# A change to a kernel

A Trainium2 kernel in raw Bass. Each change is traced through the code before it is run; then its result is given, and at the end why.

## The inputs

From the reference program:

~~~python
kernel_name = 'mk_decoder_preln_d1_seqx_r4_ae3bd0'
~~~

The reference program's inputs, by name, type and shape:

~~~text
x: float32 [8, 256, 256]
ctx_1024: float32 [8, 77, 256]
mask_BxSxS2_bk1: bool [8, 256, 77]
L0_attn_W_q: float32 [256, 256]
L0_attn_W_k: float32 [256, 256]
L0_attn_W_v: float32 [256, 256]
L0_attn_W_o: float32 [256, 256]
L0_xattn_W_Q: float32 [256, 1024]
L0_xattn_W_K: float32 [256, 1024]
L0_xattn_W_V: float32 [256, 1024]
L0_xattn_W_O: float32 [1024, 256]
L0_ffn_W_fc: float32 [1024, 256]
L0_ffn_b_fc: float32 [1024]
L0_ffn_A_fc: float32 [16, 256]
L0_ffn_B_fc: float32 [1024, 16]
L0_ffn_W_proj: float32 [256, 1024]
L0_ffn_b_proj: float32 [256]
L0_ffn_A_proj: float32 [16, 1024]
L0_ffn_B_proj: float32 [256, 16]
~~~

## The kernel

This version passes the check below. Parts that the changes do not touch are left out, as marked.

~~~python
from contextlib import ExitStack
import numpy as np
import concourse.bass as bass
from concourse import mybir
P = 128
F32 = mybir.dt.float32
F32R = mybir.dt.float32r
BF16 = mybir.dt.bfloat16
U8 = mybir.dt.uint8
# ... lines 10 to 20 stand in the diff
    NB, T, D = x.shape
    QT = T // P
    KD = D // P
    H = 16
    DH = D // H
    HH = H // 2
# ... lines 27 to 31 left out
    R = Afc.shape[1]
    F = wfcT.shape[1]
    FM = F // P
    PAIR = 2 * S2
    W = 256
    STK = 3 * DH
    SX = STK + 2
    SCALE = float(DH) ** -0.5
    XSCALE = float(DX) ** -0.5
    with ExitStack() as ctx:
        def sb(name, shape, dt=F32):
            return ctx.enter_context(nc.sbuf_tensor(name, shape, dt))
        def sem(name):
            return ctx.enter_context(nc.semaphore(name))
        bank = ctx.enter_context(nc.psum_tensor("banks", [P, 8, 512], F32))
        def halves(b, w=W):
            return bank[:, b, :].rearrange("p (a n) -> p a n", n=w)
        ident = sb("ident", [P, P])
        ident_bf = sb("ident_bf", [P, P], BF16)
        causal_qk = sb("causal_qk", [P, 2, P], BF16)
# ... lines 52 to 57 left out
        KW = (XM - 1) * PAIR + W
        low_shapes = {"wqkv": [P, KD, 3 * D], "wo": [P, KD, D], "wq2": [P, KD, XD], "wo2": [P, XM, D],
                      "wfc": [P, KD, F], "wpj": [P, FM, D], "q2": [P, XM, T], "k2": [P, KW]}
        with ExitStack() as before:
            raws, raws_hi = ({name: before.enter_context(nc.sbuf_tensor(name + part, [P, int(np.prod(shape[1:]))], F32))
                              for name, shape in low_shapes.items()} for part in ("_raw", "_raw_hi"))
# ... lines 64 to 77 left out
        attn = sb("attn", [P, QT, D])
        attn_s = [v[:] for v in pair("attn", [P, KD, T])]
        rc_a = sb("rc_a", [P, QT, H])
        q_stack = sb("q_stack", [P, HH, T], F32R)
        k_stack = sb("k_stack", [P, HH, T], F32R)
        v_aug = sb("v_aug", [P, QT, H, 32])
# ... lines 84 to 90 stand in the diff
        x2 = sb("x2", [P, QT, D])
        st_b = sb("st_b", [P, QT, 6])
        mv_b = sb("mv_b", [P, QT, 2])
        rs_b = sb("rs_b", [P, QT, 1])
        xbT = pair("xbT", [P, KD, T])
        hid = q2
# ... lines 97 to 99 left out
        mask_bf = sb("mask_bf", [P, QT, 2, S2], BF16)
# ... lines 101 to 114 left out
        NS = NB * S2
# ... lines 116 to 129 left out
        wmax = sb("wmax", [P, 2, 2])
# ... lines 131 to 133 left out
        rot_dram = nc.dram_tensor("rot_dram", [2, 2, 2, P, T], F32, kind="Internal").ap()
        v2_dram = nc.dram_tensor("v2_dram", [NS, XD], F32, kind="Internal").ap()
        block = ctx.enter_context(nc.Block())
        trig_ld, const_ld, const_ok, k2_zero = sem("trig_ld"), sem("const_ld"), sem("const_ok"), sem("k2_zero")
        weights = ("qkv", "ctx", "wk", "wv", "wo", "fc", "pj", "wo2", "wq")
        w_ld = [sem(f"{w}_ld") for w in weights]
        w_hi = [sem(f"{w}_hi") for w in weights]
        w_lo = [sem(f"{w}_lo") for w in weights]
        kx_ps, kx_ok, kx_st = sem("kx_ps"), sem("kx_ok"), [sem(f"kx_st{g}") for g in range(2)]
        vx_ps, vx_ok, vx_st = sem("vx_ps"), sem("vx_ok"), sem("vx_st")
# ... lines 144 to 150 stand in the diff
        lna_st, lna_mv, lna_rs, xn_a_ok = sem("lna_st"), sem("lna_mv"), sem("lna_rs"), sem("xn_a_ok")
        xaT_ps, xaT_hi, xaT_lo = sem("xaT_ps"), sem("xaT_hi"), sem("xaT_lo")
        qk_ps, v_ps, v_ok = sem("qk_ps"), sem("v_ps"), sem("v_ok")
        trig, rot_ok, rot_hi, rot_lo = sem("trig"), sem("rot_ok"), sem("rot_hi"), sem("rot_lo")
        rot_st, stack_ld = sem("rot_st"), sem("stack_ld")
        shift_ld = [sem("shift_ld0"), sem("shift_ld1")]
        s_ps, s_max = sem("s_ps"), sem("s_max")
        m_split, mT_ps, mT_ok = sem("m_split"), sem("mT_ps"), sem("mT_ok")
        st_ps, p_ok, pv_ps, causal_ok = sem("st_ps"), sem("p_ok"), sem("pv_ps"), sem("causal_ok")
        u_ok, ut_ps, rca_ok, att_ok = sem("u_ok"), sem("ut_ps"), sem("rca_ok"), sem("att_ok")
        atT_ps, att_hi, att_lo = sem("atT_ps"), sem("att_hi"), sem("att_lo")
        lna_ve, lnb_ve = sem("lna_ve"), sem("lnb_ve")
        o_ps, x1_ok = sem("o_ps"), sem("x1_ok")
        lnb_st, lnb_mv, lnb_rs, xn_b_ok = sem("lnb_st"), sem("lnb_mv"), sem("lnb_rs"), sem("xn_b_ok")
        xbT_ps, xbT_hi, xbT_lo = sem("xbT_ps"), sem("xbT_hi"), sem("xbT_lo")
        mask_ld, mask_ok, k2_ld, v2_ld = sem("mask_ld"), sem("mask_ok"), sem("k2_ld"), sem("v2_ld")
        k2_hi, k2_lo = sem("k2_hi"), sem("k2_lo")
        q2_ps, q2_hi, q2_lo = sem("q2_ps"), sem("q2_hi"), sem("q2_lo")
        s2_ps, mx2_ok, sub_ok, e2_ok = sem("s2_ps"), sem("mx2_ok"), sem("sub_ok"), sem("e2_ok")
        sm2_ok, rc2_ok, nrm_ok = sem("sm2_ok"), sem("rc2_ok"), sem("nrm_ok")
        t2_ps, p2T_ok, c2_ps, c2_hi, c2_lo = (sem(n) for n in ("t2_ps", "p2T_ok", "c2_ps", "c2_hi", "c2_lo"))
        o2_ps, x2_ok, x2b_ok = sem("o2_ps"), sem("x2_ok"), sem("x2b_ok")
        fc_ps, gl_ok, hid_hi, hid_lo = sem("fc_ps"), sem("gl_ok"), sem("hid_hi"), sem("hid_lo")
        y_ps, y_ok, y_st = sem("y_ps"), sem("y_ok"), sem("y_st")
        def score_bank(h):
            return (h if h < 10 else h + 1) % 3
        MAX_BANKS = (1, 2)
        def shifted_bank(a, g):
# ... lines 179 to 184 stand in the diff
                for i in range(2, NB - 2):
                    step(i, i - 1, i + 1, i + 2)
                step(NB - 2, NB - 3, NB - 1, None)
                step(NB - 1, NB - 2, None, None)
                drain(NB - 1)
            return run
        STACK_DMAS = 16
        QKV_W, CTX_W, WK_W, WV_W, WO_W, FC_W, PJ_W, WO2_W, WQ_W = range(9)
# ... lines 193 to 196 left out
        def own_keys(v):
            return [v[64 * p:64 * p + DX, 0:XM * PAIR].rearrange("p (m a s) -> p m a s", a=2, s=S2)[:, :, p, :]
# ... lines 199 to 202 left out
        def load_raw(eng, k, *views):
            for dst, src in views:
                eng.dma_start(dst, src).then_inc(w_ld[k], 16)
        def tiles(k, n):
            return raw_of[k].rearrange("p (k n) -> p k n", n=n)
        def rows(w):
            return w.rearrange("(k p) n -> p k n", p=P)
        @block.sync
        def _(sp):
            def first_input():
                sp.dma_start(x_in[:], x[0].rearrange("(q p) d -> p q d", p=P)).then_inc(x_ld, 16)
            def weight(k):
                if k == QKV_W:
                    load_raw(sp, k, *[(tiles(k, 3 * D)[:, :, j * D:(j + 1) * D], rows(w))
                                      for j, w in enumerate((wqT, wkT, wvT))])
                elif k == FC_W:
                    sp.wait_ge(vx_ps, 2 * VT)
                    load_raw(sp, k, (tiles(k, F), rows(wfcT)))
                else:
                    source, n = {CTX_W: (ctxT, NS), WK_W: (wK, XD), WV_W: (wV, XD), WO_W: (woT, D), PJ_W: (wpjT, D),
                                 WO2_W: (wO, D), WQ_W: (wQ, XD)}[k]
                    load_raw(sp, k, (tiles(k, n), rows(source)))
# ... lines 225 to 227 left out
            def biases():
                sp.dma_start(bfc_t[:], bfc).then_inc(const_ld, 16)
                sp.dma_start(bpj_t[:], bpj.broadcast_to([P, D])).then_inc(const_ld, 16)
# ... lines 231 to 240 left out
            def store_rotated(n):
                sp.wait_ge(stack_ld, 16 * STACK_DMAS * n)
                sp.sem_inc(waited_sp, 1)
                for w in range(2):
                    for piece, done in ((0, rot_hi), (1, rot_lo)):
                        sp.wait_ge(done, 2 * n + w + 1)
# ... lines 247 to 249 left out
            def stacks(n, half):
                if half == 0:
                    sp.wait_ge(rot_st, 16 * 4 * (n + 1))
                    sp.sem_inc(waited_sp, 1)
                if not (isinstance(n, int) and n == 0):
                    sp.wait_ge(st_ps, HH * (n - 1) + HH // 2 * (half + 1))
                    sp.sem_inc(waited_sp, 1)
                part = slice(half * HH // 2, (half + 1) * HH // 2)
                for w, (stack, pieces, one) in enumerate(((q_stack, 0, 2 * DH), (k_stack, DH, 0))):
                    rows = rot_dram[w].rearrange("c j (i g p) t -> p (c j i) g t", g=HH, p=2)
                    for p in range(2):
                        at = 64 * p + pieces
                        sp.dma_start(stack[at:at + 2 * DH, part, :].bitcast(F32),
                                     rows[p, :, part]).then_inc(stack_ld, 16)
                        at = 64 * p + one
                        sp.dma_start(stack[at:at + DH, part, :].bitcast(F32),
                                     rows[p, 0:DH, part]).then_inc(stack_ld, 16)
# ... lines 267 to 270 left out
            def shifts(a, half):
                sp.wait_ge(mT_ok, 2 * a + half + 1)
                sp.sem_inc(waited_sp, 1)
                part = slice(half * HH // 2, (half + 1) * HH // 2)
                for p in range(2):
                    sp.dma_start(q_stack[64 * p + STK:64 * p + SX, part, :].bitcast(F32),
                                 mnegT[32 * half + p * HH:32 * half + (p + 1) * HH, :].bitcast(F32)).then_inc(shift_ld[half], 16)
# ... lines 278 to 298 left out
            def first():
# ... lines 300 to 329 left out
                weight(FC_W)
# ... lines 331 to 360 left out
            elements(first, step, drain)(sp)
        @block.gpsimd
        def _(pool):
            pool.memset(ident[:], 0.0)
            pool.memset(causal_qk[:], 0.0).then_inc(const_ok, 1)
# ... lines 366 to 373 stand in the diff
            pool.memset(v_aug[:], 0.0).then_inc(const_ok, 1)
# ... lines 375 to 383 stand in the diff
                pool.memset(lora_b, 0.0).then_inc(up_zero, 1)
                pool.dma_start(lora_a, Apj).then_inc(lora_rows_ld, 16)
                pool.wait_ge(up_zero, 2)
                for group in range(4):
                    pool.dma_start(lora_b[32 * group:32 * group + R, :], BfcT).then_inc(lora_rows_ld, 16)
# ... lines 389 to 392 left out
            def clear_keys():
                pool.wait_ge(vx_ps, 2 * VT)
                for v in k2:
                    last = pool.memset(v[:].bitcast(F32), 0.0)
                last.then_inc(k2_zero, 1)
# ... lines 398 to 401 left out
            def rotate(a, w):
# ... lines 403 to 406 left out
                pool.tensor_tensor(rot[:, w, 1, :], tcos[:, 1, :], tsin[:, 0, :], ALU.add).then_inc(rot_ok, 1)
# ... lines 408 to 416 left out
            def normalise(b, g):
                pool.wait_ge(rc2_ok, 4 * b + g + 1)
                pool.tensor_tensor(sc2[g % 2], sc2[g % 2],
                                   rc2[:, g % 2].rearrange("p g a -> p g a ()").broadcast_to([P, 4, 2, S2]),
                                   ALU.mult).then_inc(nrm_ok, 1)
            def causal(a, g):
                pool.wait_ge(p_ok, HH * a + g + 1)
                pool.sem_inc(waited_pool, 1)
                n = 2 * g % 8
                for h in (n, n + 1):
                    diagonal = probs[:, h, 0:2 * P].rearrange("p (c n) -> p c n", n=P)
                    last = pool.affine_select(out=diagonal, in_=diagonal, compare_op=ALU.is_ge, fill=0.0, base=0,
                                              pattern=[[0, 2], [1, P]], channel_multiplier=-1)
                last.then_inc(causal_ok, 1)
            def residual_bias(b):
# ... lines 432 to 435 left out
                for q in range(QT):
                    last = pool.tensor_tensor(x2b[:, q, :], x2[:, q, :], bpj_t[:], ALU.add)
                last.then_inc(x2b_ok, 1)
            def store_result(b):
                pool.wait_ge(y_ok, b + 1)
                pool.dma_start(out[b].rearrange("(q p) d -> p q d", p=P), y).then_inc(y_st, 16)
            def first():
                inverse_deviation(rs_a, lna_ve, lna_rs, 0)
                rotate(0, 0)
# ... lines 445 to 451 stand in the diff
                causal(0, 1)
                store_values(0)
                causal(0, 2)
                causal(0, 3)
                store_values(1)
# ... lines 457 to 464 left out
                clear_keys()
                inverse_deviation(rs_b, lnb_ve, lnb_rs, 0)
                rotate(2, 0)
                rotate(2, 1)
                normalise(0, 0)
# ... lines 470 to 476 stand in the diff
                causal(1, 2)
                causal(1, 3)
                causal(1, 4)
                inverse_deviation(rs_a, lna_ve, lna_rs, 3)
                causal(1, 5)
# ... lines 482 to 524 left out
        def _(pe):
            def product(dst, w, x_, first, last, **kw):
                pe.matmul(dst, w[0], x_[0], start=first, stop=False, **kw)
                pe.matmul(dst, w[0], x_[1], start=False, stop=False, **kw)
                return pe.matmul(dst, w[1], x_[0], start=False, stop=last, **kw)
            def both(pr, *index):
                return [v[index] for v in pr]
            def keys(m):
# ... lines 533 to 535 left out
                for half in range(2):
                    n = 2 * m + half
                    if n >= 4:
                        pe.wait_ge(kx_ok, n - 3)
                    for k in range(KD):
                        mm = product(bank[:, 3 + n % 4, 0:HS], both(wk2, slice(None), k, slice(m * P, m * P + P)),
                                     both(ctx_s, slice(None), k, slice(half * HS, (half + 1) * HS)),
                                     k == 0, k == KD - 1)
                    mm.then_inc(kx_ps, 1)
            def values2(t):
# ... lines 546 to 548 left out
                rows = min(P, NS - t * P)
                for half in range(2):
                    n = 2 * t + half
                    if n >= 4:
                        pe.wait_ge(vx_ok, n - 3)
                    for k in range(KD):
                        mm = product(bank[0:rows, 3 + n % 4, :], both(ctx_s, slice(None), k, slice(t * P, t * P + rows)),
# ... lines 556 to 563 stand in the diff
                    pe.wait_ge(lora_add, c)
                for j in range(2):
                    m = 2 * c + j
                    mm = pe.matmul(bank[:, 7, j * D:(j + 1) * D], lora_a[:, m * P:(m + 1) * P], x2[0:R, 1, :],
                                   start=True, stop=True)
                mm.then_inc(down_ps, 1)
            def transpose_a(a):
                if isinstance(a, int) and a == 0:
                    pe.wait_ge(const_ok, 7)
# ... lines 573 to 577 left out
                for k in range(KD):
                    for q in range(QT):
                        mm = pe.transpose(bank[:, 1, k * T + q * P:k * T + (q + 1) * P],
                                          xn_a[:, q, k * P:(k + 1) * P], ident[:])
                mm.then_inc(xaT_ps, 1)
            def project(a, w):
# ... lines 584 to 590 left out
                for j in range(2):
                    for k in range(KD):
                        mm = product(halves(2 - w)[:, j, :],
                                     both(wqkv, slice(None), k, slice(w * D + j * P, w * D + (j + 1) * P)),
                                     both(xaT, slice(None), k), k == 0, k == KD - 1)
                mm.then_inc(qk_ps, 1)
            def project_v(a):
                pe.wait_ge(trig, 2 * a + 1)
                for q in range(QT):
                    for k in range(KD):
                        mm = product(halves(2)[:, q, :], both(xaT, slice(None), k, slice(q * P, (q + 1) * P)),
                                     both(wqkv, slice(None), k, slice(2 * D, 3 * D)), k == 0, k == KD - 1)
                mm.then_inc(v_ps, 1)
            def scores(a, g, rotated):
# ... lines 605 to 608 left out
                        pe.wait_ge(xbT_lo, 2 * a - 1)
                elif g == 1:
                    pe.wait_ge(v_ok, a + 1)
                    pe.wait_ge(s_max, H * a + 1)
                else:
                    pe.wait_ge(s_max, H * a + (2 * g if g == 5 else 2 * g - 1))
# ... lines 615 to 632 stand in the diff
                mm.then_inc(mT_ps, 1)
            def shifted(a, g):
                if g % 4 == 0:
# ... lines 636 to 641 stand in the diff
                for k in (1, 0):
                    for p in range(2):
                        rows = slice(64 * p, 64 * p + SX)
                        mm = pe.matmul(halves(bk + p)[:, 1 - k, k * P:T], k_stack[rows, g, k * P:(k + 1) * P],
                                       q_stack[rows, g, k * P:T], start=(k == 1), stop=(k == 0), skip_group_check=True)
                mm.then_inc(st_ps, 1)
            def weigh(a, g):
                pe.wait_ge(causal_ok, HH * a + 2 * g + 2)
# ... lines 650 to 654 left out
                dst = halves(2)[:, g % 2, :]
                for j in range(4):
                    pe.matmul(dst[32 * j:32 * j + 32, :], v_aug[:, 0, 4 * g + j, :],
                              probs[:, (4 * g + j) % 8, P:3 * P], start=True, stop=False, skip_group_check=True)
                for j in range(4):
                    mm = pe.matmul(dst[32 * j:32 * j + 32, P:T], v_aug[:, 1, 4 * g + j, :],
                                   probs[:, (4 * g + j) % 8, 0:P], start=False, stop=True, skip_group_check=True)
                mm.then_inc(pv_ps, 1)
            def turn_a(a):
                pe.wait_ge(u_ok, 2 * a + 2)
                for q in range(QT):
                    for g in range(4):
                        mm = pe.transpose(bank[:, q, g * P:(g + 1) * P], unnorm[:, g, q * P:(q + 1) * P], ident[:])
                mm.then_inc(ut_ps, 1)
            def turn_back_a(a):
                pe.wait_ge(att_ok, a + 1)
                for k in range(KD):
                    for q in range(QT):
                        mm = pe.transpose(bank[:, 0, k * T + q * P:k * T + (q + 1) * P],
                                          attn[:, q, k * P:(k + 1) * P], ident[:])
                mm.then_inc(atT_ps, 1)
            def output_a(a):
# ... lines 677 to 680 left out
                for q in range(QT):
                    for k in range(KD):
                        mm = product(halves(0)[:, q, :], both(attn_s, slice(None), k, slice(q * P, (q + 1) * P)),
                                     both(wo, slice(None), k), k == 0, k == KD - 1)
                mm.then_inc(o_ps, 1)
            def transpose_b(b, n):
                pe.wait_ge(xn_b_ok, 2 * b + n + 1)
                for k in range(KD):
                    for q in range(QT):
                        mm = pe.transpose(bank[:, 7 * n, k * T + q * P:k * T + (q + 1) * P],
                                          xn_b[:, q, k * P:(k + 1) * P], ident[:])
                mm.then_inc(xbT_ps, 1)
            def queries(b, g):
# ... lines 694 to 700 left out
                for c in range(2):
                    m = 2 * g + c
                    for k in range(KD):
                        mm = product(halves(3 + g)[:, c, :], both(wq2, slice(None), k, slice(m * P, (m + 1) * P)),
                                     both(xbT, slice(None), k), k == 0, k == KD - 1)
                mm.then_inc(q2_ps, 1)
            def scores2(b, g):
                if g == 0:
                    pe.wait_ge(q2_lo, 4 * b + 2)
                    pe.wait_ge(mask_ok, b + 1)
                    pe.wait_ge(k2_lo, 2 * b + 2)
                else:
                    pe.wait_ge(sub_ok, 4 * b + g)
# ... lines 714 to 722 stand in the diff
                                     skip_group_check=True)
                mm.then_inc(s2_ps, 1)
            def transpose2(b, g):
                pe.wait_ge(nrm_ok, 4 * b + g + 1)
                if g == 0:
                    pe.wait_ge(q2_lo, 4 * b + 4)
                else:
                    pe.wait_ge(c2_lo, 4 * b + g)
                for c in range(2):
                    for p in range(2):
                        for q in range(QT):
                            mm = pe.transpose(bank[0:S2, 5 + c, p * T + q * P:p * T + (q + 1) * P],
                                              sc2[g % 2][:, c * QT + q, p, :], ident[:])
                mm.then_inc(t2_ps, 1)
            def weigh2(b, g):
# ... lines 738 to 740 left out
                for c in range(2):
                    for j in range(4):
                        col = (2 * g + c) * P + 32 * j
                        mm = pe.matmul(halves(5)[32 * j:32 * j + 32, c, :], v2[:, col:col + 32],
                                       p2T[:, 2 * c + j // 2, :], start=True, stop=True, skip_group_check=True)
                mm.then_inc(c2_ps, 1)
            def output2(b, g):
                if g == 0:
                    pe.wait_ge(y_ok, b)
                    if isinstance(b, int) and b == 0:
                        pe.wait_ge(w_lo[WO2_W], 1)
                        pe.wait_ge(lora_add, 4)
                pe.wait_ge(c2_hi, 4 * b + g + 1)
                pe.wait_ge(c2_lo, 4 * b + g + 1)
                for c in range(2):
                    m = 2 * g + c
                    for q in range(QT):
                        mm = product(halves(7)[:, q, :], both(c2, slice(None), c, slice(q * P, (q + 1) * P)),
                                     both(wo2, slice(None), m), m == 0 and q == 0, m == XM - 1,
                                     skip_group_check=True)
                mm.then_inc(o2_ps, 1)
            def narrow(b):
# ... lines 763 to 766 left out
                for k in range(KD):
                    for piece in range(2):
                        mm = pe.matmul(bank[:, 7, 0:T], up_a[:, k, :], xbT[piece][:, k, :],
                                       start=(k == 0 and piece == 0), stop=(k == KD - 1 and piece == 1))
                mm.then_inc(up_ps, 1)
            def hidden(b, g):
                if g == 0:
# ... lines 774 to 780 stand in the diff
                    dst = halves(3 + g)[:, c, :]
                    for k in range(KD):
                        for piece in range(2):
                            pe.matmul(dst, wfc[0][:, k, m * P:(m + 1) * P], xbT[piece][:, k, :],
                                      start=(k == 0 and piece == 0), stop=False)
                    mm = pe.matmul(dst, up_b[:, m * P:(m + 1) * P], up_x[:], start=False, stop=True)
                mm.then_inc(fc_ps, 1)
            def project_down(b, g):
# ... lines 789 to 791 left out
                for c in range(2):
                    m = 2 * g + c
                    for q in range(QT):
                        mm = product(halves(7)[:, q, :], both(hid, slice(None), m, slice(q * P, (q + 1) * P)),
                                     both(wpj, slice(None), m), m == 0 and q == 0, m == FM - 1,
                                     skip_group_check=True)
                if g == 3:
                    mm.then_inc(y_ps, 1)
            def first():
                transpose_a(0)
                project(0, 0)
                project(0, 1)
                project_v(0)
                keys(0)
                transpose_a(1)
                keys(1)
                project(1, 0)
# ... lines 809 to 814 stand in the diff
                scores(0, 1, 2)
                scores(0, 2, 2)
                keys(6)
                scores(0, 3, 2)
                scores(0, 4, 2)
                transpose_max(0, 0)
# ... lines 821 to 859 left out
                scores(1, 1, 3)
                scores2(0, 1)
                scores(1, 2, 3)
                transpose2(0, 0)
                lora_down(3)
                scores(1, 3, 3)
                weigh2(0, 0)
                scores2(0, 2)
                scores(1, 4, 3)
                transpose2(0, 1)
                output2(0, 0)
                weigh2(0, 1)
                scores2(0, 3)
                transpose_max(1, 0)
                scores(1, 5, 3)
                transpose2(0, 2)
                output2(0, 1)
# ... lines 877 to 882 stand in the diff
                transpose_max(1, 1)
                output2(0, 3)
                shifted(1, 0)
                shifted(1, 1)
                shifted(1, 2)
                shifted(1, 3)
# ... lines 889 to 1029 left out
        def _(act):
            def split_hi(k):
                if k == PJ_W:
                    act.wait_ge(lora_add, 4)
# ... lines 1034 to 1037 left out
            def keys(m):
                for half in range(2):
                    n = 2 * m + half
                    act.wait_ge(kx_ps, n + 1)
                    act.activation(k_slots[m][:, half * HS:(half + 1) * HS], bank[:, 3 + n % 4, 0:HS],
                                   ACT.Copy).then_inc(kx_ok, 1)
            def values2(t):
                rows = min(P, NS - t * P)
                if t == 0:
                    act.wait_ge(kx_st[0], K_STORES[0])
                for half in range(2):
                    n = 2 * t + half
                    act.wait_ge(vx_ps, n + 1)
                    act.activation(v_stage[t][0:rows, half * 512:(half + 1) * 512], bank[0:rows, 3 + n % 4, :],
                                   ACT.Copy).then_inc(vx_ok, 1)
            def copy(dst, src, done):
                act.activation(dst, src, ACT.Copy).then_inc(done, 1)
            def xaT_part(a):
                act.wait_ge(xaT_ps, a + 1)
                act.wait_ge(v_ps, a)
                copy(xaT[0][:].rearrange("p k t -> p (k t)"), bank[:, 1, :], xaT_hi)
# ... lines 1059 to 1067 left out
            def maxima(a, half):
                act.wait_ge(mT_ps, 2 * a + half + 1)
                act.wait_ge(shift_ld[half], 16 * 2 * a)
                copy(mnegT[32 * half:32 * half + H, :], bank[0:H, MAX_BANKS[half], 0:T], mT_ok)
            def exponentials(a, g, rotated):
                act.wait_ge(st_ps, HH * a + g + 1)
# ... lines 1074 to 1079 left out
                bk = shifted_bank(a, g)[0]
                n = 2 * g % 8
                act.activation(probs[:, n:n + 2, :], bank[:, bk:bk + 2, P:4 * P], ACT.Exp,
                               scale=SCALE).then_inc(p_ok, 1)
# ... lines 1084 to 1088 left out
            def attention_hi(a):
                act.wait_ge(atT_ps, a + 1)
                copy(attn_s[0].rearrange("p k t -> p (k t)"), bank[:, 0, :], att_hi)
            def xbT_part(b, n):
                act.wait_ge(xbT_ps, 2 * b + n + 1)
                act.wait_ge(fc_ps if n == 0 else q2_ps, 4 * b + 4 * n)
                copy(xbT[0][:].rearrange("p k t -> p (k t)"), bank[:, 7 * n, :], xbT_hi)
# ... lines 1096 to 1104 left out
            def exponentials2(b, g):
                act.wait_ge(sub_ok, 4 * b + g + 1)
                act.activation(sc2[g % 2], sc2[g % 2], ACT.Exp, scale=XSCALE).then_inc(e2_ok, 1)
            def probabilities2(b, g):
# ... lines 1109 to 1113 left out
                copy(p2T.rearrange("p (c a) t -> p c (a t)", c=2), bank[0:S2, 5:7, :], p2T_ok)
# ... lines 1115 to 1118 left out
            def narrow(b):
                act.wait_ge(up_ps, b + 1)
                act.wait_ge(fc_ps, 4 * b)
                copy(up_x[:], bank[:, 7, 0:T], up_hi)
            def hidden(b, g):
# ... lines 1124 to 1131 left out
                for c in range(2):
                    m = 2 * g + c
                    last = act.activation(gl[:, g % 2, c, :], halves(3 + g)[:, c, :], ACT.Gelu,
                                          scale=wscale[:, 0:1], bias=bfc_t[:, m:m + 1])
                last.then_inc(gl_ok, 1)
# ... lines 1137 to 1306 left out
        def _(dve):
            def split_lo(k):
                dve.wait_ge(w_hi[k], 1)
                dve.tensor_tensor(split_to[k][1], raw_of[k], split_to[k][0].bitcast(F32),
                                  ALU.subtract).then_inc(w_lo[k], 1)
            def largest(n, k):
                dve.wait_ge(w_ld[k], 16)
# ... lines 1314 to 1326 stand in the diff
                    dve.tensor_scalar(w, w, ROUND, QMAX, ALU.subtract, ALU.min).then_inc(wstep[n], 1)
                elif k == FC_W:
                    dve.tensor_scalar(split_to[k][0], w, -QMAX - 1.0, None, ALU.max).then_inc(wstep[n], 1)
                else:
                    dve.tensor_scalar(w, w, -QMAX - 1.0, wscale[:, n:n + 1], ALU.max, ALU.mult).then_inc(wstep[n], 1)
            def up_weights():
                dve.wait_ge(up_zero, 1)
                dve.wait_ge(lora_ld, 16 * 2)
                for group in range(4):
                    last = dve.tensor_copy(up_a[:, :, 32 * group:32 * group + R], up_raw[:])
                last.then_inc(up_a_ok, 1)
# ... lines 1338 to 1344 stand in the diff
                dve.tensor_copy(up_b, lora_b).then_inc(up_b_ok, 1)
                dve.wait_ge(up_b_ok, 2)
                low(up_b[64:96, :], lora_b[64:96, :], up_b[64:96, :], up_b_ok)
            def narrow_lo(b):
                dve.wait_ge(up_hi, b + 1)
# ... lines 1350 to 1356 stand in the diff
            def statistics(src, st, mv, rs, sems, ve_ok, n):
                st_ok, mv_ok, rs_ok, xn_ok = sems
                for q in range(QT):
                    last = dve.bn_stats(st[:, q, :], src[:, q, :])
                last.then_inc(st_ok, 1)
                dve.wait_ge(st_ok, n + 1)
                dve.sem_inc(waited_dve, 1)
                for q in range(QT):
                    last = dve.bn_aggr(mv[:, q, :], st[:, q, :])
                last.then_inc(mv_ok, 1)
                dve.wait_ge(mv_ok, n + 1)
                dve.tensor_scalar(rs[:], mv[:, :, 1:2], EPS, None, ALU.add).then_inc(ve_ok, 1)
            def norm(src, xn, mv, rs, sems, n):
                st_ok, mv_ok, rs_ok, xn_ok = sems
                dve.wait_ge(rs_ok, n + 1)
                for q in range(QT):
                    last = dve.tensor_scalar(xn[:, q, :], src[:, q, :], mv[:, q, 0:1], rs[:, q, :],
                                             ALU.subtract, ALU.mult)
                last.then_inc(xn_ok, 1)
            def low(dst, src, hi, done):
                dve.tensor_tensor(dst, src, hi.bitcast(F32), ALU.subtract).then_inc(done, 1)
# ... lines 1378 to 1385 left out
            def xaT_part(a):
                dve.wait_ge(xaT_hi, a + 1)
                low(xaT[1][:].rearrange("p k t -> p (k t)"), bank[:, 1, :],
                    xaT[0][:].rearrange("p k t -> p (k t)"), xaT_lo)
            def rotary(a, w):
# ... lines 1391 to 1400 left out
                for dst, table in ((tcos, cos_t), (tsin, sin_t)):
                    last = dve.tensor_tensor(dst, halves(2 - w),
                                             table[:].rearrange("p t -> p () t").broadcast_to([P, 2, T]), ALU.mult)
                last.then_inc(trig, 1)
            def maxima(a, h):
# ... lines 1406 to 1426 stand in the diff
                dve.reciprocal(rc_a[:], u[:, :, :, DH]).then_inc(rca_ok, 1)
                dve.wait_ge(rca_ok, a + 1)
                for q in range(QT):
                    last = dve.tensor_tensor(attn[:, q, :].rearrange("p (h d) -> p h d", h=H), u[:, q, :, 0:DH],
                                             rc_a[:, q].rearrange("p h -> p h ()").broadcast_to([P, H, DH]), ALU.mult)
                last.then_inc(att_ok, 1)
            def attention_lo(a):
                dve.wait_ge(att_hi, a + 1)
                low(attn_s[1].rearrange("p k t -> p (k t)"), bank[:, 0, :],
                    attn_s[0].rearrange("p k t -> p (k t)"), att_lo)
            def residual_a(a):
# ... lines 1438 to 1440 left out
                dve.tensor_tensor(x1[:], halves(0), x_res[:], ALU.add).then_inc(x1_ok, 1)
            def context_keys(b):
                for p, (lo, raw, hi) in enumerate(zip(own_keys(k2[1]), own_keys(raws["k2"]), own_keys(k2[0]))):
                    dve.wait_ge(k2_hi, 2 * b + p + 1)
                    low(lo, raw, hi, k2_lo)
            def mask_bias(b):
                dve.wait_ge(mask_ld, 16 * (b + 1))
                dve.wait_ge(s2_ps, 4 * b)
                for q in range(QT):
                    last = dve.tensor_scalar(mask_bf[:, q], mask_u8[:, q:q + 1, :].broadcast_to([P, 2, S2]),
                                             NEG, None, ALU.mult)
                last.then_inc(mask_ok, 1)
# ... lines 1453 to 1460 left out
            def xbT_part(b, n):
                dve.wait_ge(xbT_hi, 2 * b + n + 1)
                low(xbT[1][:].rearrange("p k t -> p (k t)"), bank[:, 7 * n, :],
                    xbT[0][:].rearrange("p k t -> p (k t)"), xbT_lo)
            def queries(b, g):
                dve.wait_ge(q2_hi, 4 * b + g + 1)
                low(q2[1][:, 2 * g:2 * g + 2], halves(3 + g), q2[0][:, 2 * g:2 * g + 2], q2_lo)
            def softmax2(b, g):
                r = g % 2
                dve.wait_ge(s2_ps, 4 * b + g + 1)
                ps = bank[:, 3:5, :].rearrange("p c (q n) -> p (c q) n", q=2)[:, :, 0:PAIR] \
                    .rearrange("p g (a s) -> p g a s", a=2)
                dve.tensor_reduce(mx2[:, r], ps, AX_X, ALU.max).then_inc(mx2_ok, 1)
# ... lines 1474 to 1478 left out
                dve.tensor_tensor(sc2[r], ps, mx2[:, r].rearrange("p g a -> p g a ()").broadcast_to([P, 4, 2, S2]),
                                  ALU.subtract).then_inc(sub_ok, 1)
            def sums2(b, g):
                r = g % 2
                dve.wait_ge(e2_ok, 4 * b + g + 1)
                dve.tensor_reduce(sm2[:, r], sc2[r], AX_X, ALU.add).then_inc(sm2_ok, 1)
                dve.wait_ge(sm2_ok, 4 * b + g + 1)
                dve.reciprocal(rc2[:, r], sm2[:, r]).then_inc(rc2_ok, 1)
            def context_lo(b, g):
                dve.wait_ge(c2_hi, 4 * b + g + 1)
                low(c2[1][:], halves(5), c2[0][:], c2_lo)
            def residual_b(b):
                dve.wait_ge(o2_ps, 4 * b + 4)
                dve.wait_ge(x2b_ok, b)
                dve.tensor_tensor(x2[:], halves(7), x1[:], ALU.add).then_inc(x2_ok, 1)
            def hidden_lo(b, g):
                dve.wait_ge(hid_hi, 4 * b + g + 1)
                low(hid[1][:, 2 * g:2 * g + 2], gl[:, g % 2], hid[0][:, 2 * g:2 * g + 2], hid_lo)
            def result(b):
# ... lines 1498 to 1500 left out
                dve.tensor_tensor(y, halves(7), x2b, ALU.add).then_inc(y_ok, 1)
            def first():
# ... lines 1503 to 1514 left out
                largest(1, PJ_W)
# ... lines 1516 to 1527 left out
                scale(1, PJ_W)
# ... lines 1529 to 1552 left out
                norm_b(0, 0)
                rotary(2, 0)
                xbT_part(0, 0)
                context_keys(0)
                mask_bias(0)
                queries(0, 0)
                queries(0, 1)
                rotary(2, 1)
                add_lora(1, PJ_W, 2)
                softmax2(0, 0)
                maxima(1, 0)
                maxima(1, 1)
                queries(0, 2)
                maxima(1, 2)
                sums2(0, 0)
                queries(0, 3)
                maxima(1, 3)
                softmax2(0, 1)
                maxima(1, 4)
                maxima(1, 5)
                maxima(1, 6)
                sums2(0, 1)
                add_lora(1, PJ_W, 3)
                context_lo(0, 0)
                split_lo(WO2_W)
                maxima(1, 7)
                split_max(1, 0)
                maxima(1, 8)
                maxima(1, 9)
                softmax2(0, 2)
                largest(0, FC_W)
                sums2(0, 2)
                context_lo(0, 1)
                softmax2(0, 3)
                maxima(1, 10)
                maxima(1, 11)
                sums2(0, 3)
                maxima(1, 12)
                maxima(1, 13)
                context_lo(0, 2)
                maxima(1, 14)
                maxima(1, 15)
                split_max(1, 1)
                context_lo(0, 3)
                scale(0, FC_W)
                quantise(0, FC_W, 0)
                residual_b(0)
                statistics_b(0, 1)
                norm_b(0, 1)
                quantise(0, FC_W, 1)
                xbT_part(0, 1)
                quantise(0, FC_W, 2)
                up_rows()
                context_keys(1)
# ... lines 1607 to 1728 left out
def rotary_tables(tokens, head_width, repeat):
    half = head_width // 2
    theta = np.float32(10000.0) ** (np.float32(-2.0) * np.arange(half, dtype=np.float32) / np.float32(head_width))
    angles = np.arange(tokens, dtype=np.float32)[None, :] * theta.astype(np.float32)[:, None]
    rows = [np.repeat(f(angles).astype(np.float32), repeat, axis=0) for f in (np.cos, np.sin)]
    return rows
def kernel(x, ctx_1024, mask_BxSxS2_bk1, L0_attn_W_q, L0_attn_W_k, L0_attn_W_v, L0_attn_W_o, L0_xattn_W_Q,
# ... lines 1736 to 1739 left out
    H = 16
# ... lines 1741 to 1768 left out
~~~

## The check

Each version is built for the chip and then run in the instruction-level simulator with its race detector on. The run must end, and the outputs must be finite and agree with the reference within bounds. A version can fail by a data race, a semaphore race, a deadlock, NaN or inf, wrong values, a read of memory that it has not written, or a refusal by the build. The simulator fills memory that was never written with NaN and refuses most reads of bytes that still belong to an earlier tile.

## Change 1, to the kernel above

~~~diff
--- before.py
+++ after.py
@@ -10,11 +10,11 @@
 ALU = mybir.AluOpType
 ACT = mybir.ActivationFunctionType
 AX_X = mybir.AxisListType.X
-RMAX = bass.bass_isa.ReduceOp.max
 EPS = 1e-5
 QMAX = 127.0
 ROUND = 12582912.0
 NEG = -float(2.0 ** 100)
+HUGE = 3.0e38
 LORA_SCALE = 2.0
 def decoder_layer(nc, x, ctxT, mask, wqT, wkT, wvT, woT, wQ, wK, wV, wO, wfcT, bfc, Afc, BfcT,
                   wpjT, bpj, Apj, BpjT, cos, sin, out):
@@ -84,7 +84,7 @@
         probs = sb("probs", [P, 8, 3 * P])
         tcos = probs[:, 0:4, :].rearrange("p a b -> p (a b)")[:, 0:2 * T].rearrange("p (j t) -> p j t", j=2)
         tsin = probs[:, 4:8, :].rearrange("p a b -> p (a b)")[:, 0:2 * T].rearrange("p (j t) -> p j t", j=2)
-        mneg = sb("mneg", [P, 3, 2, HH])
+        mneg = sb("mneg", [P, 2, 2, HH])
         mneg_s = sb("mneg_s", [P, 2, QT, 2, 2, HH // 2], F32R)
         mnegT = sb("mnegT", [64, T], F32R)
         x1 = sb("x1", [P, QT, D])
@@ -144,7 +144,7 @@
         lora_ld, lora_rows_ld, down_ps, lora_add = sem("lora_ld"), sem("lora_rows_ld"), sem("down_ps"), sem("lora_add")
         up_zero, up_a_ok, up_b_ok = sem("up_zero"), sem("up_a_ok"), sem("up_b_ok")
         up_ps, up_hi, up_lo = sem("up_ps"), sem("up_hi"), sem("up_lo")
-        wmax_ok, wmax_all = [sem("fc_max"), sem("pj_max")], [sem("fc_max_all"), sem("pj_max_all")]
+        wmax_ok, wmax_ps = [sem("fc_max"), sem("pj_max")], [sem("fc_max_ps"), sem("pj_max_ps")]
         wstep = [sem("fc_step"), sem("pj_step")]
         waited_sp, waited_dve, waited_pool = sem("waited_sp"), sem("waited_dve"), sem("waited_pool")
         x_ld, xres_ld = sem("x_ld"), sem("xres_ld")
@@ -179,6 +179,8 @@
             if a == 0 or g < 3:
                 return 0, 1
             return (5, 2) if g % 2 else (0, 2)
+        def largest_of(n):
+            return bank[:, 7, 0:P] if n == 1 else bank[:, 1, 3 * P:4 * P]
         def elements(first, step, drain):
             def run(eng):
                 first()
@@ -366,8 +368,8 @@
             pool.wait_ge(const_ok, 1)
             pool.affine_select(out=ident[:], in_=ident[:], compare_op=ALU.not_equal, fill=1.0, base=0,
                                pattern=[[-1, P]], channel_multiplier=1).then_inc(const_ok, 1)
-            pool.affine_select(out=causal_qk[:], in_=causal_qk[:], compare_op=ALU.is_ge, fill=NEG, base=0,
-                               pattern=[[0, 2], [-1, P]], channel_multiplier=1).then_inc(const_ok, 1)
+            pool.affine_select(out=causal_qk[:, 1], in_=causal_qk[:, 1], compare_op=ALU.is_ge, fill=NEG, base=0,
+                               pattern=[[-1, P]], channel_multiplier=1).then_inc(const_ok, 1)
             pool.wait_ge(const_ok, 2)
             pool.tensor_copy(ident_bf[:], ident[:]).then_inc(const_ok, 1)
             pool.memset(half_a[:], -0.5)
@@ -375,9 +377,6 @@
             pool.wait_ge(const_ok, 5)
             pool.memset(v_aug[:, :, :, DH:DH + 1], 1.0).then_inc(const_ok, 1)
             pool.memset(k_stack[:].bitcast(F32), 1.0).then_inc(const_ok, 1)
-            def quantiser(n):
-                pool.wait_ge(wmax_ok[n], 1)
-                pool.partition_all_reduce(wmax[:, n, 1:2], wmax[:, n, 0:1], P, RMAX).then_inc(wmax_all[n], 1)
             def lora_rows():
                 pool.wait_ge(kx_st[1], K_STORES[1])
                 pool.memset(up_a[:].bitcast(F32), 0.0).then_inc(up_zero, 1)
@@ -445,7 +444,6 @@
                 rotate(0, 1)
                 inverse_deviation(rs_a, lna_ve, lna_rs, 1)
                 rotate(1, 0)
-                quantiser(1)
                 rotate(1, 1)
                 lora_rows()
                 causal(0, 0)
@@ -470,7 +468,6 @@
                 normalise(0, 1)
                 normalise(0, 2)
                 normalise(0, 3)
-                quantiser(0)
                 inverse_deviation(rs_b, lnb_ve, lnb_rs, 1)
                 causal(1, 0)
                 causal(1, 1)
@@ -556,8 +553,14 @@
                                      both(wfc, slice(None), k, slice(half * 512, (half + 1) * 512)),
                                      k == 0, k == KD - 1)
                     mm.then_inc(vx_ps, 1)
+            def spread_largest(n):
+                pe.wait_ge(wmax_ok[n], 1)
+                if n == 1:
+                    pe.wait_ge(const_ok, 7)
+                pe.transpose(largest_of(n), wmax[:, n, 0:1].broadcast_to([P, P]), ident[:]).then_inc(wmax_ps[n], 1)
             def lora_down(c):
                 if c == 0:
+                    pe.wait_ge(wstep[1], 1)
                     pe.wait_ge(lora_ld, 16 * 2)
                     pe.wait_ge(lora_rows_ld, 16 * 5)
                 else:
@@ -615,18 +618,15 @@
                 if g == 6:
                     pe.wait_ge(mT_ok, 2 * a + 1)
                 banks = (score_bank(2 * g), score_bank(2 * g + 1))
-                for bk in banks:
-                    pe.matmul(bank[:, bk, P:3 * P], ident_bf[:], causal_qk[:].rearrange("p a n -> p (a n)"),
-                              start=True, stop=False, skip_group_check=True)
                 for q in (1, 0):
                     for p in range(2):
                         rows = slice(64 * p, 64 * p + STK)
                         keys_q = (q + 1) * P
                         mm = pe.matmul(halves(banks[p])[:, 1 - q, 0:keys_q], q_stack[rows, g, q * P:(q + 1) * P],
-                                       k_stack[rows, g, 0:keys_q], start=False, stop=(q == 0), skip_group_check=True)
+                                       k_stack[rows, g, 0:keys_q], start=(q == 1), stop=(q == 0), skip_group_check=True)
                 mm.then_inc(s_ps, 1)
             def transpose_max(a, half):
-                pe.wait_ge(m_split, 6 * a + 3 * half + 3)
+                pe.wait_ge(m_split, 4 * a + 2 * half + 2)
                 for q in range(QT):
                     mm = pe.transpose(bank[0:H, MAX_BANKS[half], q * P:(q + 1) * P],
                                       mneg_s[:, half, 1 - q].rearrange("p a c h -> p (a c h)").bitcast(F32), ident[:])
@@ -636,6 +636,8 @@
                     pe.wait_ge(shift_ld[g // 4], 16 * 2 * (a + 1))
                 if g == 0:
                     pe.wait_ge(s_max, H * a + H)
+                    if a == 1:
+                        pe.wait_ge(wstep[0], 1)
                 bk, back = shifted_bank(a, g)
                 if g >= back and (a == 0 or g != 3):
                     pe.wait_ge(p_ok, HH * a + g + 1 - back)
@@ -714,9 +716,8 @@
                 for c in range(2):
                     m = 2 * g + c
                     dst = halves(3 + c)
-                    for q in range(QT):
-                        pe.matmul(dst[:, q, 0:PAIR], ident_bf[:], mask_bf[:, q].rearrange("p a s -> p (a s)"),
-                                  start=(q == 0), stop=False, skip_group_check=True)
+                    pe.matmul(dst[:, :, 0:PAIR], ident_bf[:], mask_bf[:].rearrange("p q a s -> p q (a s)"),
+                              start=True, stop=False, skip_group_check=True)
                     for q in range(QT):
                         mm = product(dst[:, q, :], both(q2, slice(None), m, slice(q * P, (q + 1) * P)),
                                      both(k2, slice(None), slice(m * PAIR, m * PAIR + W)), False, q == QT - 1,
@@ -774,7 +775,7 @@
                     pe.wait_ge(c2_lo, 4 * b + 4)
                     pe.wait_ge(up_lo, b + 1)
                     if isinstance(b, int) and b == 0:
-                        pe.wait_ge(wstep[0], 5)
+                        pe.wait_ge(wstep[0], 6)
                         pe.wait_ge(up_b_ok, 3)
                 for c in range(2):
                     m = 2 * g + c
@@ -809,6 +810,7 @@
                 keys(2)
                 keys(3)
                 project(1, 1)
+                spread_largest(1)
                 keys(4)
                 scores(0, 0, 2)
                 keys(5)
@@ -877,6 +879,7 @@
                 scores(1, 6, 3)
                 weigh2(0, 2)
                 scores(1, 7, 3)
+                spread_largest(0)
                 transpose2(0, 3)
                 output2(0, 2)
                 weigh2(0, 3)
@@ -1314,13 +1317,15 @@
                 dve.tensor_reduce(wmax[:, n, 0:1], raw_of[k], AX_X, ALU.max,
                                   apply_absolute_value=True).then_inc(wmax_ok[n], 1)
             def scale(n, k):
-                dve.wait_ge(wmax_all[n], 1)
+                dve.wait_ge(wmax_ps[n], 1)
+                dve.tensor_reduce(wmax[:, n, 1:2], largest_of(n), AX_X, ALU.max).then_inc(wstep[n], 1)
+                dve.wait_ge(wstep[n], 1)
                 dve.tensor_scalar(wscale[:, n:n + 1], wmax[:, n, 1:2], 1.0 / QMAX, None, ALU.mult).then_inc(wstep[n], 1)
-                dve.wait_ge(wstep[n], 1)
+                dve.wait_ge(wstep[n], 2)
                 dve.reciprocal(winv[:, n:n + 1], wscale[:, n:n + 1]).then_inc(wstep[n], 1)
             def quantise(n, k, part):
                 w = raw_of[k]
-                dve.wait_ge(wstep[n], 2 + part)
+                dve.wait_ge(wstep[n], 3 + part)
                 if part == 0:
                     dve.tensor_scalar(w, w, winv[:, n:n + 1], ROUND, ALU.mult, ALU.add).then_inc(wstep[n], 1)
                 elif part == 1:
@@ -1338,7 +1343,7 @@
                 dve.wait_ge(up_a_ok, 1)
                 low(up_a[:, :, 96:96 + R], up_raw[:], up_a[:, :, 96:96 + R], up_a_ok)
             def up_rows():
-                dve.wait_ge(wstep[0], 5)
+                dve.wait_ge(wstep[0], 6)
                 dve.wait_ge(lora_rows_ld, 16 * 5)
                 dve.tensor_scalar(lora_b, lora_b, winv[:, 0:1], LORA_SCALE, ALU.mult, ALU.mult).then_inc(up_b_ok, 1)
                 dve.wait_ge(up_b_ok, 1)
@@ -1350,7 +1355,7 @@
                 low(up_x[32:64, :], bank[32:64, 7, 0:T], up_x[32:64, :], up_lo)
             def add_lora(n, k, c):
                 w = raw_of[k][:, c * 512:(c + 1) * 512]
-                dve.wait_ge(wstep[n], 5)
+                dve.wait_ge(wstep[n], 6)
                 dve.wait_ge(down_ps, c + 1)
                 dve.scalar_tensor_tensor(out=w, in0=bank[:, 7, :], scalar=LORA_SCALE, in1=w,
                                          op0=ALU.mult, op1=ALU.add).then_inc(lora_add, 1)
@@ -1406,21 +1411,23 @@
                 if h % 2 == 0:
                     dve.wait_ge(s_ps, HH * a + h // 2 + 1)
                 if h == 0:
-                    dve.wait_ge(m_split, 6 * a)
-                dve.tensor_reduce(mneg[:, :, h % 2, h // 2], bank[:, score_bank(h), 0:3 * P].rearrange("p (c n) -> p c n", n=P),
-                                  AX_X, ALU.max, negate=True).then_inc(s_max, 1)
+                    dve.wait_ge(m_split, 4 * a)
+                held = bank[:, score_bank(h), 0:3 * P]
+                for row, (at, bias) in enumerate(((slice(0, 2 * P), causal_qk[:].rearrange("p a n -> p (a n)")),
+                                                  (slice(2 * P, 3 * P), causal_qk[:, 1]))):
+                    last = dve.tensor_tensor_reduce(out=held[:, at], in0=held[:, at], in1=bias, scale=-1.0, scalar=HUGE,
+                                                    op0=ALU.add, op1=ALU.min,
+                                                    accum_out=mneg[:, row, h % 2, h // 2:h // 2 + 1])
+                last.then_inc(s_max, 1)
             def split_max(a, half):
-                done = 6 * a + 3 * half
+                done = 4 * a + 2 * half
                 part = slice(half * HH // 2, (half + 1) * HH // 2)
                 dve.wait_ge(s_max, H * a + HH * (half + 1))
                 if a > 0:
                     dve.wait_ge(mT_ps, 2 * a + half - 1)
-                dve.tensor_tensor(mneg[:, 1, :, part], mneg[:, 0, :, part], mneg[:, 1, :, part],
-                                  ALU.min).then_inc(m_split, 1)
+                dve.tensor_copy(mneg_s[:, half, :, :, 0, :], mneg[:, :, :, part]).then_inc(m_split, 1)
                 dve.wait_ge(m_split, done + 1)
-                dve.tensor_copy(mneg_s[:, half, :, :, 0, :], mneg[:, 1:3, :, part]).then_inc(m_split, 1)
-                dve.wait_ge(m_split, done + 2)
-                low(mneg_s[:, half, :, :, 1, :], mneg[:, 1:3, :, part], mneg_s[:, half, :, :, 0, :], m_split)
+                low(mneg_s[:, half, :, :, 1, :], mneg[:, :, :, part], mneg_s[:, half, :, :, 0, :], m_split)
             def attention(a):
                 dve.wait_ge(ut_ps, a + 1)
                 u = bank[:, 0:QT, :].rearrange("p q (h e) -> p q h e", h=H)
~~~

### Trace

1. Hunks in order:
 - RMAX is removed and HUGE = 3.0e38 added.
 - `mneg` shrinks from 3 rows to 2.
 - `wmax_all` becomes `wmax_ps`.
 - `largest_of` names bank 7 columns 0:128 (n=1) or bank 1 columns 384:512 (n=0).
 - The affine_select covers only `causal_qk[:, 1]`.
 - The pool `quantiser` and its two calls go.
 - PE gains `spread_largest`; `lora_down(0)` gains a `wstep[1]` wait.
 - `scores` loses its mask matmuls and q=1 now starts the group.
 - `transpose_max` counts 4 per element instead of 6.
 - `shifted(1, 0)` gains a `wstep[0]` wait.
 - `scores2` merges two mask matmuls into one.
 - `wstep` totals move from 5 to 6.
 - `maxima` becomes two `tensor_tensor_reduce` calls, and `split_max` drops its min.

2. Is the mask in place for the DVE? Pool increments `const_ok` at the causal memset (1), ident select (2), causal select (3), bf16 copy (4), v_aug memset (5), ones column (6) and k_stack (7). The select follows `pool.wait_ge(const_ok, 1)`. PE takes `const_ok, 7` in `transpose_a(0)`, before any `s_ps`, and DVE waits on `s_ps` before reading `causal_qk`. `causal_qk[:, 0]` holds the memset zeros. Written and ordered.

3. Do the columns match? q=1 writes `halves(...)[:, 0, 0:256]`, columns 0:256, keys 0..255. Its bias is causal_qk flattened: zero for keys 0..127, the triangle for 128..255. q=0 writes columns 256:384 and gets `causal_qk[:, 1]`. Row 0 is therefore query block 1 and row 1 is block 0, as the old rows 1:3 were, and `transpose_max` still reads `1 - q`. With scale -1, the min of -(s + bias) is -max. Masked entries become about +2^100, under HUGE, so the seed never wins. Scale acting before the reduction is the reading that matches the operands; the Trainium skill does not say.

4. Are operands legal? in0 and out are fp32 PSUM, in1 is SBUF, and accum_out is a [P,1] SBUF slice. That is one PSUM tensor input, which the Trainium skill's PSUM page allows, and a 4-byte PSUM write, also allowed. In-place use is element for element. DVE and PSUM operands hold.

5. Accumulation bits in `scores`: for each p the q=1 matmul starts bank `banks[p]`, clearing its bits. q=0 then has start=False onto columns 256:384, whose bits are clear, so it overwrites. The two p values use distinct banks: g=0 gives 0 and 1, g=5 gives (11%3, 12%3) = 2 and 0, g=7 gives 0 and 1. No stale sum is added.

6. Score bank reuse now that DVE writes there: g=1 uses banks 2 and 0 and waits `s_max` 1, so h=0 is finished. g=5 waits 10, so h=9 (bank 0) and h=8 (bank 2) are finished. g=7 waits 13, so h=12 (bank 1) is finished and h=11 (bank 0) too. `s_max` rides on the second of the two reductions, on a FIFO engine. The reuse is covered.

7. `m_split`: each half adds 2 and waits done+1 between. For a=1, half=1, done=6, the copy gives 7, low gives 8, and `transpose_max(1,1)` waits 4+2+2=8. For a=0, half 0, it waits 2. `maxima` with h=0 waits 4a, the full total of the previous element. Shapes are [P,2,2,4] on both sides. RAW on mneg is covered by the `s_max` wait.

8. `wstep`: reduce 1, scale 2, reciprocal 3; quantise part 0 waits 3 and gives 4, part 1 waits 4 and gives 5, part 2 waits 5 and gives 6. `add_lora`, `up_rows` and `hidden` wait 6. Agreed.

9. Does `spread_largest` deliver the maximum? The stationary or moving column is wmax[i] repeated 128 times; transposed, every partition holds all 128 values. DVE reduces over 128 and writes `wmax[:, n, 1:2]`, a column PE does not read. `wmax_ok[n]` orders the read of column 0.

10. Bank 7, n=1: the keys use 3 + n%4, at most bank 6. The next writer, `lora_down(0)`, waits `wstep[1]` 1, after the DVE read. Deadlock? PE issues it after `project(1, 1)`. The old pool order put `quantiser(1)` behind `rotate(1, 0)`, so `scale(1)` had to follow `rotary(1, 0)`. The DVE lines between `largest` and `scale` are left out; no printed line shows a cycle.

11. Bank 1, n=0: issued after `scores(1, 7, 3)`, which put h=15 into bank 1 columns 0:384. `spread_largest(0)` waits only `wmax_ok[0]`, given by `largest(0, FC_W)`, ahead of `maxima(1, 10)`. `maxima(1, 15)` reads and writes bank 1 columns 0:384. Is it ordered with the transpose into 384:512? Not by a semaphore. The bytes are disjoint, but the bank and quadrants are the same, which the Trainium skill's PSUM page says collides if simultaneous.

12. Timing of that pair: the transpose follows scores(1,7) at once on PE, its wait already met, since `s_max` 29 implies `maxima(1, 12)` and so `largest`. DVE must first see `s_ps` 16, then run both reductions of h=14 over 384 columns in bank 0, at least 384/0.96 = 400 ns plus fixed costs. A 128-column transpose is about 390 ns isolated in bf16; an fp32 one is not timed there. `context_lo(0, 2)` may push DVE later still. Overlap is unlikely, yet not excluded by a semaphore.

13. Later users of bank 1: `shifted(1, 0)` writes banks 0 and 1 including 384:512. It waits `wstep[0]` 1, and DVE reaches `scale(0)` after `split_max(1, 1)` and `context_lo(0, 3)`, both fed by PE work issued before `shifted(1, 0)`. No cycle, no overwrite. Transpose clearing bits in bank 1 harms no open group: h=15 is closed.

14. `scores2`: output [P,2,PAIR] within one bank, moving [P,2,PAIR], one start. Columns beyond PAIR stay clear and the products overwrite there. Same sums as before.

15. Forecast: counts, layouts and bits agree. The riskiest new access is the transpose into bank 1 beside `maxima(1, 15)`; bytes are disjoint and the two h=14 reductions separate them in time, while `pe.wait_ge(wstep[0], 1)` closes the later overwrite. A bank-wide ordering check would name a data race; otherwise a pass is expected.

Verdict before the run: it passes the check (chance of passing: 62 in 100).

### Result

The version failed with a data race.

~~~text
PsumBankConflict: PSUM bank conflict (core 0): DVE READ(banks) and the earlier PE WRITE(banks) both use PSUM bank 1, partitions 0-31, and nothing orders them: the earlier instruction is PE instruction #612 and engine DVE is only synchronized with PE instructions through #611.
Prior Instruction I-1871 :  PE Matmult wait:S[fc_max]>=1 out=[dt.float32@banks_set+896:[[4096, 128], [1, 128]]] in=[dt.float32@ident_set:[[128, 128], [1, 128]], dt.float32@wmax_set:[[4, 128], [0, 128]]] start_tensor_calc=True stop_tensor_calc=True is_transpose=True tile_size=(128, 128) tile_position=(0, 0)  update:S[fc_max_ps]++1
Current Instruction I-7195 : DVE TENSOR_TENSOR_REDUCE_ADD_MIN out=[dt.float32@banks_set+512:[[4096, 128], [1, 256]], dt.float32@mneg_set+15:[[32, 128], [1, 1]]] in=[dt.float32@banks_set+512:[[4096, 128], [1, 256]], dt.bfloat16@causal_qk_set:[[256, 128], [1, 256]], 300000000000000000000000000000000000000, -1] isa_opcode=174 verify=True op_name=TENSOR_TENSOR_REDUCE_ADD_MIN rd1_en=True subdim=0 shape=CustomDveShape.TTSS imm2=0.0 row=1 perf_max=0 stateful=False 
~~~

## Trying a fix

Step 11 found this fault: PE instruction #612, the `fc_max` transpose at `banks` + 896, and the DVE reduction at `banks` + 512 share bank 1 unordered; DVE knows PE only through #611. Issuing the transpose behind `transpose_max(1, 1)` makes it follow `maxima(1, 15)` through `m_split`.

~~~diff
--- before.py
+++ after.py
@@ -880,9 +880,9 @@
                 weigh2(0, 2)
                 scores(1, 7, 3)
-                spread_largest(0)
                 transpose2(0, 3)
                 output2(0, 2)
                 weigh2(0, 3)
                 transpose_max(1, 1)
+                spread_largest(0)
                 output2(0, 3)
                 shifted(1, 0)
~~~

`transpose_max(1, 1)` waits for `m_split` 8, which DVE gives only after `s_max` 32, so every maximum has left bank 1. DVE needs `weigh2(0, 3)` before `scale(0, FC_W)`, and that stays ahead of the moved call, so no cycle appears; `shifted(1, 0)` still waits for `wstep[0]`. No count or space total changes. What could still fail is a fault hidden so far, such as the sense of `scale=-1.0` in the new reduction or a conflict in left-out lines. Chance of passing: 86 in 100.

The patched version passed the check.

The run confirms the cure: every access of `maxima(1, 15)` to bank 1 now precedes the transpose, by the existing `m_split` wait, and no second fault showed; the patched version was not run on a chip. The new reduction and its other counts stay. The patch gives up only the chance for this transpose to run before the last maxima are split. A wait for `s_max` 32 inside `spread_largest(0)` at its old place would supply the same order; it was not tried, and the ScalarE order that it would have to fit is left out.

## Why change 1 failed

The check applies its rule per bank and partitions, as the Trainium skill's PSUM page does: disjoint columns do not exempt the pair. Before the change the largest weight was reduced on Pool by `partition_all_reduce` in SBUF, and the next PE write to bank 1 was `shifted(1, 0)`, behind `pe.wait_ge(s_max, H * a + H)`.

The skill says simultaneous access raises `PSUM_COLLISION` and can spoil data. Whether the two would overlap on a chip was not tested: DVE has the two head-14 reductions to run before the head-15 ones, so harm is unclear.

The trace in hindsight. Step 11 reached the exact pair and wrote "Not by a semaphore". Step 12 then weighed it by duration, calling overlap "unlikely, yet not excluded by a semaphore", and step 15 let "the two h=14 reductions separate them in time" carry the verdict. The assumption was that an estimated gap could stand in for an order. The printed lines already settled it: `mm.then_inc(s_ps, 1)` precedes the transpose on PE, and DVE's first wait on `wmax_ps[0]` comes after `maxima(1, 15)`.

Step 12's estimate also leaned on a bf16 transpose time for an fp32 one, which it admitted was untimed. Step 13 was right about the later overwrite, but `pe.wait_ge(wstep[0], 1)` holds back only the PE writes from `shifted(1, 0)` on; it does not order the transpose against the head-15 access. The patched version keeps that wait and lets the one in `transpose_max(1, 1)` cover the earlier access. The recounts of `score_bank`, `m_split` and `wstep` in steps 6 to 8 hold.

To carry over. When a new PE write borrows spare columns of a PSUM bank, find the semaphore edge that orders it against every other engine's access to that bank and quadrant. Disjoint columns or an estimated time gap do not supply that edge.
